# A change to a kernel

A Trainium2 kernel in Tile for eight cores. Each change is traced through the code before it is run; then its result is given, and at the end why.

## The inputs

From the reference program:

~~~python
kernel_name = 'mk_macaron_d1_jaxref_r8_884b83'
~~~

The reference program's inputs, by name, type and shape, before any split over the cores:

~~~text
L0_attn_hidden_states: bfloat16 [8, 512, 128]
L0_attn_Wq: bfloat16 [128, 128]
L0_attn_bq: bfloat16 [128]
L0_attn_Wk: bfloat16 [128, 128]
L0_attn_bk: bfloat16 [128]
L0_attn_Wv: bfloat16 [128, 128]
L0_attn_bv: bfloat16 [128]
L0_attn_Wo: bfloat16 [128, 128]
L0_attn_bo: bfloat16 [128]
L0_attn_memory_keys: bfloat16 [1, 4096, 128]
L0_attn_memory_values: bfloat16 [1, 4096, 128]
L0_attn_memory_age: bfloat16 [1, 4096]
L0_ffn_gate_w: bfloat16 [8, 128]
L0_ffn_expert_bias: bfloat16 [8]
L0_ffn_w_up: bfloat16 [8, 176, 128]
L0_ffn_w_down: bfloat16 [8, 128, 176]
L0_ffn_shared_w_up: bfloat16 [176, 128]
L0_ffn_shared_w_down: bfloat16 [128, 176]
~~~

## The kernel

This version passes the check below. Lines that stand in the diff are not repeated here, as marked.

~~~python
import concourse.tile as tile
from concourse import bass, mybir
from concourse.masks import make_identity
F32 = mybir.dt.float32
BF = mybir.dt.bfloat16
ACTF = mybir.ActivationFunctionType
ALU = mybir.AluOpType
AX = mybir.AxisListType
P = 128
NT = 4
D = 128
NU = 14
MC = 32
SCALE = 128.0 ** -0.5
def input_shard_spec():
    return {"L0_attn_hidden_states": (("core_a", "core_b", "hbm"), None, None)}
# ... lines 17 to 22 stand in the diff
        tc.sbuf_pool(name="work", bufs=2) as wk,
        tc.psum_pool(name="ps", bufs=1) as ps,
    ):
        xt = cst.tile([P, NT, D], BF, name="xt")
        nc.sync.dma_start(out=xt[:], in_=x_in[0].rearrange("(p t) d -> p t d", p=P))
        wuA = cst.tile([P, 8, D], BF, name="wuA")
# ... lines 29 to 345 stand in the diff
                cc.remote_dma_broadcast_einops(ev[i][:].rearrange("p r t d -> p r (t d)"), o3[i][:].rearrange("p t d -> p (t d)"),
                                               remote_sem=cc.sems[i], repeat="R p f -> S p R f")
            for i in range(len(groups)):
                cc.wait_inc(cc.sems[i], 16, acquire=[ev[i][:]])
        of = out.rearrange("r (p t) d -> p r t d", p=P)
        for i, (t0, n) in enumerate(groups):
            nc.sync.dma_start(out=of[:, :, t0:t0 + n, :], in_=ev[i][:])
~~~

## The check

Each version is built for the chip and then run in the instruction-level simulator with its race detector on. The run must end, and the outputs must be finite and agree with the reference within bounds. A version can fail by a data race, a semaphore race, a deadlock, NaN or inf, wrong values, a read of memory that it has not written, or a refusal by the build. The simulator fills memory that was never written with NaN and refuses most reads of bytes that still belong to an earlier tile. Tile gives a tile its slot at its first write; tiles of one tag take their slots in the order in which the code first writes them, while other ready work may be reordered; a deadlock over slots is found when the kernel is built.

## Change 1, to the kernel above

~~~diff
--- before.py
+++ after.py
@@ -17,6 +17,7 @@
 def kernel(tc, ins, outs):
     nc = tc.nc
     out = outs[0]
+    groups = [(0, 2), (2, 2)]
     x_in = ins["L0_attn_hidden_states"]
     with (
         tc.sbuf_pool(name="const", bufs=1) as cst,
@@ -29,317 +30,468 @@
         nc.scalar.dma_start(out=wuA[:], in_=ins["L0_ffn_w_up"][:, 0:128, :].rearrange("e h d -> h e d"))
         gw = cst.tile([8, D], BF, name="gw")
         nc.sync.dma_start(out=gw[:], in_=ins["L0_ffn_gate_w"][:, :])
-        eb = cst.tile([P, 8], BF, name="eb")
-        nc.sync.dma_start(out=eb[:], in_=ins["L0_ffn_expert_bias"][:].unsqueeze(0).to_broadcast([P, 8]))
+        wsu = cst.tile([88, 2, D], BF, name="wsu")
+        nc.sync.dma_start(out=wsu[:], in_=ins["L0_ffn_shared_w_up"].rearrange("(p c) d -> p c d", c=2))
         wuB = cst.tile([P, 4, D], BF, name="wuB")
         nc.gpsimd.memset(wuB[:], 0.0)
         wu2 = ins["L0_ffn_w_up"][:, 128:176, :].rearrange("(k a) h d -> a h k d", a=2)
         for a in range(2):
             nc.scalar.dma_start(out=wuB[64 * a:64 * a + 48, :, :], in_=wu2[a])
-        wsu = cst.tile([88, 2, D], BF, name="wsu")
-        nc.sync.dma_start(out=wsu[:], in_=ins["L0_ffn_shared_w_up"].rearrange("(p c) d -> p c d", c=2))
         wd = cst.tile([P, 8, 176], BF, name="wd")
-        nc.scalar.dma_start(out=wd[:], in_=ins["L0_ffn_w_down"].rearrange("e d h -> d e h"))
+        nc.sync.dma_start(out=wd[:], in_=ins["L0_ffn_w_down"].rearrange("e d h -> d e h"))
         wsd = cst.tile([P, 176], BF, name="wsd")
-        nc.sync.dma_start(out=wsd[:], in_=ins["L0_ffn_shared_w_down"][:, :])
-        wq = cst.tile([P, D], BF, name="wq")
-        nc.sync.dma_start(out=wq[:], in_=ins["L0_attn_Wq"][:, :])
-        bq = cst.tile([P, 1], BF, name="bq")
-        nc.sync.dma_start(out=bq[:], in_=ins["L0_attn_bq"][:].unsqueeze(1))
+        nc.scalar.dma_start(out=wsd[:], in_=ins["L0_ffn_shared_w_down"][:, :])
+        eb = cst.tile([P, 8], BF, name="eb")
+        nc.scalar.dma_start(out=eb[:], in_=ins["L0_ffn_expert_bias"][:].unsqueeze(0).to_broadcast([P, 8]))
         kk = cst.tile([P, MC, D], BF, name="kk")
         nc.sync.dma_start(out=kk[:], in_=ins["L0_attn_memory_keys"][0].rearrange("(p c) d -> p c d", c=MC))
+        wq = cst.tile([P, D], BF, name="wq")
+        bq = cst.tile([P, 1], BF, name="bq")
         wo = cst.tile([P, D], BF, name="wo")
-        nc.sync.dma_start(out=wo[:], in_=ins["L0_attn_Wo"][:, :])
         bo = cst.tile([P, D], BF, name="bo")
-        nc.sync.dma_start(out=bo[:], in_=ins["L0_attn_bo"][:].unsqueeze(0).to_broadcast([P, D]))
         vv = cst.tile([P, MC, 130], BF, name="vv")
-        nc.gpsimd.memset(vv[:, :, 128:130], 1.0)
         nc.sync.dma_start(out=vv[:, :, 0:128], in_=ins["L0_attn_memory_values"][0].rearrange("(p c) d -> p c d", c=MC))
         ident = cst.tile([P, P], BF, name="ident")
         make_identity(nc, ident[:])
+        nc.gpsimd.dma_start(out=wq[:], in_=ins["L0_attn_Wq"][:, :])
+        nc.gpsimd.dma_start(out=wo[:], in_=ins["L0_attn_Wo"][:, :])
+        nc.gpsimd.dma_start(out=bq[:], in_=ins["L0_attn_bq"][:].unsqueeze(1))
+        nc.gpsimd.dma_start(out=bo[:], in_=ins["L0_attn_bo"][:].unsqueeze(0).to_broadcast([P, D]))
+        junk = cst.tile([P, 512], BF, name="junk")
         mhalf = cst.tile([P, NT], F32, name="mhalf")
-        nc.vector.memset(mhalf[:], -0.5)
         avgm = cst.tile([P, P], BF, name="avgm")
-        nc.vector.memset(avgm[:], -SCALE / P)
         cen = cst.tile([P, P], BF, name="cen")
-        nc.gpsimd.tensor_scalar(out=cen[:], in0=ident[:], scalar1=-1.0 / P, scalar2=None, op0=ALU.add)
         ones = cst.tile([P, P], BF, name="ones")
-        nc.vector.memset(ones[:], 1.0)
         selk = cst.tile([64, 9], BF, name="selk")
-        nc.vector.tensor_tensor(out=selk[:], in0=ident[0:64, 0:9], in1=ident[0:64, 9:18], op=ALU.add)
-        nc.vector.tensor_tensor(out=selk[:], in0=selk[:], in1=ident[0:64, 32:41], op=ALU.add)
-        nc.vector.tensor_tensor(out=selk[:], in0=selk[:], in1=ident[0:64, 41:50], op=ALU.add)
         sel = cst.tile([64, 9, P], BF, name="sel")
-        nc.gpsimd.tensor_copy(sel[:], selk[:].unsqueeze(2).to_broadcast([64, 9, P]))
-        rgx = {}
-        for nm in ("f0", "f1", "g0", "g1"):
-            rgx[nm] = cst.tile([P, 2, 2, 32], BF, name="rgx" + nm)
-            nc.gpsimd.memset(rgx[nm][:], 0.0)
-        def mm(o, l, r, start=True, stop=True):
-            nc.tensor.matmul(out=o, lhsT=l, rhs=r, start=start, stop=stop, skip_group_check=True)
-        def tpose(o, i, n=P):
-            nc.tensor.transpose(o, i, ident[0:n, 0:n])
-        def big(name, shape, dt):
-            return ps.tile(shape, dt, name=name, tag="sc", bufs=2)
-        def small(name, shape, dt):
-            return ps.tile(shape, dt, name=name, tag="up", bufs=2)
         gT = cst.tile([P, 8], BF, name="gT")
         S8 = cst.tile([P, 8], F32, name="S8")
         wuT = cst.tile([P, NU, P], BF, name="wuT")
         wdT = cst.tile([P, NU, D], BF, name="wdT")
         wdB = cst.tile([P, 4, 2, 64], BF, name="wdB")
-        nc.gpsimd.memset(wdB[:], 0.0)
         wqT = cst.tile([P, D], BF, name="wqT")
         woT = cst.tile([P, D], BF, name="woT")
         kT = cst.tile([P, MC, P], BF, name="kT")
-        def prep_gate():
-            t0 = small("ptg", [P, 512], BF)
-            tpose(t0[:, 0:8], gw[:], 8)
-            nc.vector.tensor_copy(gT[:], t0[:, 0:8])
-            t1 = small("pts", [P, 8], F32)
-            mm(t1[:], ones[:], gT[:])
-            nc.vector.tensor_copy(S8[:], t1[:])
-        def prep_up():
-            t1 = big("pt", [P, 16, P], BF)
-            for c in range(8):
-                tpose(t1[:, c, :], wuA[:, c, :])
-            for c in range(4):
-                tpose(t1[:, 8 + c, :], wuB[:, c, :])
-            for c in range(2):
-                tpose(t1[:, 12 + c, 0:88], wsu[:, c, :], 88)
-            nc.scalar.copy(wuT[:, 0:8, :], t1[:, 0:8, :])
-            nc.vector.tensor_copy(wuT[:, 12:14, 0:88], t1[:, 12:14, 0:88])
-            nc.vector.tensor_copy(wuT[:, 8:12, :], t1[:, 8:12, :])
-        def prep_down():
-            nc.vector.tensor_copy(wdB[:, :, :, 0:48], wd[:, :, 128:176].rearrange("d (k a) h -> d k a h", a=2))
-            t1 = big("pt", [P, 16, P], BF)
-            wsdf = wsd[:].rearrange("d (p c) -> d c p", c=2)
-            for c in range(8):
-                tpose(t1[:, c, :], wd[:, c, 0:128])
-            for c in range(4):
-                tpose(t1[:, 8 + c, :], wdB[:, c, :, :].rearrange("d a h -> d (a h)"))
-            for c in range(2):
-                tpose(t1[0:88, 12 + c, :], wsdf[:, c, :])
-            tpose(t1[:, 14, :], wq[:])
-            tpose(t1[:, 15, :], wo[:])
-            nc.scalar.copy(wdT[:, 0:8, :], t1[:, 0:8, :])
-            nc.vector.tensor_copy(wdT[:, 8:12, :], t1[:, 8:12, :])
-            nc.vector.tensor_copy(wdT[0:88, 12:14, :], t1[0:88, 12:14, :])
-            nc.vector.tensor_copy(wqT[:], t1[:, 14, :])
-            nc.vector.tensor_copy(woT[:], t1[:, 15, :])
-        def prep_k():
-            for h in range(2):
-                t1 = big("pt", [P, 16, P], BF)
-                for c in range(16):
-                    tpose(t1[:, c, :], kk[:, h * 16 + c, :])
-                nc.vector.tensor_copy(kT[:, h * 16:h * 16 + 8, :], t1[:, 0:8, :])
-                nc.scalar.copy(kT[:, h * 16 + 8:h * 16 + 16, :], t1[:, 8:16, :])
-        def stats(src, n, nm, rs):
+        shift = cst.tile([P, 1], F32, name="shift")
+        RX1 = cst.tile([P, NT, 2, 32], BF, name="RX1")
+        RX2 = {}
+        for i in range(len(groups)):
+            RX2[i] = cst.tile([P, groups[i][1], 2, 32], BF, name=f"RX2_{i}")
+        V, A, G = nc.vector, nc.scalar, nc.gpsimd
+        def mm(o, l, r, start=True, stop=True):
+            nc.tensor.matmul(out=o, lhsT=l, rhs=r, start=start, stop=stop, skip_group_check=True)
+        def tpose(o, i, n=P):
+            nc.tensor.transpose(o, i, ident[0:n, 0:n])
+        def psum(name, shape, dt, tag):
+            return ps.tile(shape, dt, name=name, tag=tag, bufs=2 if tag in ("sc", "up") else 1)
+        qT = {}
+        x1, x1b, x2, o3 = {}, {}, {}, {}
+        def ln_stats(src, n, nm):
             st = wk.tile([P, n, 6], F32, name="st" + nm, tag="st")
             mv = wk.tile([P, n, 2], F32, name="mv" + nm, tag="mv")
-            for t in range(n):
-                nc.vector.bn_stats(st[:, t, :], src[:, t, :])
-            for t in range(n):
-                nc.vector.bn_aggr(mv[:, t, :], st[:, t, :])
-            nc.gpsimd.tensor_scalar(out=rs, in0=mv[:, :, 1:2], scalar1=1e-5, scalar2=None, op0=ALU.add)
-            nc.gpsimd.tensor_tensor(out=rs, in0=rs, in1=mhalf[:, 0:n].unsqueeze(2), op=ALU.pow)
-            return mv
-        def layernorm_T(src, n, nm):
             rs = wk.tile([P, n, 1], F32, name="rs" + nm, tag="rs")
-            mv = stats(src, n, nm, rs[:])
+            for t in range(n):
+                V.bn_stats(st[:, t, :], src[:, t, :])
+            for t in range(n):
+                V.bn_aggr(mv[:, t, :], st[:, t, :])
+            V.tensor_scalar(out=rs[:], in0=mv[:, :, 1:2], scalar1=1e-5, scalar2=None, op0=ALU.add)
+            G.tensor_tensor(out=rs[:], in0=rs[:], in1=mhalf[:, 0:n].unsqueeze(2), op=ALU.pow)
+            return mv, rs
+        def ln_T(src, n, nm, tag):
+            mv, rs = ln_stats(src, n, nm)
+            yield
             xn = wk.tile([P, n, D], BF, name="xn" + nm, tag="xn")
             for t in range(n):
-                nc.vector.tensor_scalar(out=xn[:, t, :], in0=src[:, t, :], scalar1=mv[:, t, 0:1], scalar2=rs[:, t, :],
-                                        op0=ALU.subtract, op1=ALU.mult)
-            pt = small("xp" + nm, [P, n, P], BF)
+                V.tensor_scalar(out=xn[:, t, :], in0=src[:, t, :], scalar1=mv[:, t, 0:1], scalar2=rs[:, t, :],
+                                op0=ALU.subtract, op1=ALU.mult)
+            yield
+            pt = psum("xp" + nm, [P, n, P], BF, tag)
             for t in range(n):
                 tpose(pt[:, t, :], xn[:, t, :])
             xT = wk.tile([P, n * P], BF, name="xT" + nm, tag="xT")
-            nc.vector.tensor_copy(xT[:].rearrange("p (t k) -> p t k", t=n), pt[:])
-            return xT
-        def ffn(src, n, nm, exact, act_share):
+            V.tensor_copy(xT[:].rearrange("p (t k) -> p t k", t=n), pt[:])
+            yield xT
+        def pre(i):
+            n = groups[i][1]
             N = n * P
-            rg = wk.tile([P, n, 9], F32, name="rg" + nm, tag="rg")
-            RX = rgx[nm]
-            lg = None
-            if exact:
-                pt = small("xp" + nm, [P, n, P], BF)
-                for t in range(n):
-                    tpose(pt[:, t, :], src[:, t, :])
-                xT = wk.tile([P, N], BF, name="xT" + nm, tag="xT")
-                nc.vector.tensor_copy(xT[:].rearrange("p (t k) -> p t k", t=n), pt[:])
-                mv = stats(src, n, nm, rg[:, :, 8:9])
-                xcp = small("xc" + nm, [P, N], F32)
-                mm(xcp[:], cen[:], xT[:])
-                xc = wk.tile([P, N], F32, name="xcs" + nm, tag="xcs")
-                nc.scalar.copy(xc[:], xcp[:])
-            else:
-                xT = layernorm_T(src, n, nm)
-                xc = xT
-            lg = small("lg" + nm, [P, n, 8], F32)
+            nm = f"a{i}"
+            xT = None
+            for xT in ln_T(x1[i], n, nm, "dn"):
+                yield
+            qp = psum("qp" + nm, [P, N], F32, "dn")
+            mm(qp[:], wqT[:], xT[:])
+            qT[i] = wk.tile([P, N], BF, name="qT" + nm, tag="qT")
+            V.tensor_scalar(out=qT[i][:], in0=qp[:], scalar1=bq[:, 0:1], scalar2=None, op0=ALU.add)
+            yield
+        def make_shift(i):
+            sp = psum("smp", [P, 512], F32, "sc")
+            mm(sp[:], qT[i][:, 0:P], kT[:, 0:4, :].rearrange("p a b -> p (a b)"))
+            mx = wk.tile([P, 1], BF, name="mx", tag="mx")
+            V.reduce_max(mx[:], sp[:], axis=AX.X)
+            mp = psum("mp", [P, 1], F32, "dn")
+            mm(mp[:], avgm[:], mx[:])
+            V.tensor_copy(shift[:], mp[:])
+        def att(i):
+            n = groups[i][1]
+            N = n * P
+            nm = f"a{i}"
+            per = 1024 // N
+            S = MC // per
+            av = None
+            prs = {}
+            for s in range(S + 2):
+                if s < S:
+                    sc = psum("sc" + nm, [P, per, N], F32, "sc")
+                    for j in range(per):
+                        mm(sc[:, j, :], kT[:, s * per + j, :], qT[i][:])
+                    prs[s] = wk.tile([P, per, N], BF, name="pr" + nm, tag="pr", bufs=4)
+                    A.activation(out=prs[s][:], in_=sc[:], func=ACTF.Exp, bias=shift[:, 0:1], scale=SCALE)
+                if s >= 2:
+                    if av is None:
+                        av = psum("av" + nm, [P, n, 129], F32, "av")
+                    for j in range(per):
+                        c = (s - 2) * per + j
+                        for t in range(n):
+                            mm(av[:, t, :], prs[s - 2][:, j, t * P:(t + 1) * P], vv[:, c, 0:129], start=(c == 0 and t == 0), stop=(c == MC - 1))
+                yield
+            rc = wk.tile([P, n, 1], F32, name="rc" + nm, tag="rc")
+            V.reciprocal(rc[:], av[:, :, 128:129])
+            mo = wk.tile([P, n, D], BF, name="mo" + nm, tag="mo")
+            V.tensor_tensor(out=mo[:], in0=av[:, :, 0:128], in1=rc[:].to_broadcast([P, n, D]), op=ALU.mult)
+            yield
+            mp2 = psum("mT" + nm, [P, n, P], BF, "dn")
+            for t in range(n):
+                tpose(mp2[:, t, :], mo[:, t, :])
+            moT = wk.tile([P, n, P], BF, name="moT" + nm, tag="moT")
+            V.tensor_copy(moT[:], mp2[:])
+            yield
+            op = psum("op" + nm, [P, n, D], F32, "dn")
+            for t in range(n):
+                mm(op[:, t, :], moT[:, t, :], woT[:])
+            x2[i] = cst.tile([P, n, D], F32, name=f"x2_{i}")
+            V.tensor_tensor(out=x2[i][:], in0=op[:], in1=x1b[i][:], op=ALU.add)
+            yield
+        def gate2(i, act):
+            n = groups[i][1]
+            N = n * P
+            nm = f"g{i}"
+            xT = None
+            for xT in ln_T(x2[i], n, nm, "up"):
+                yield None
+            lg = psum("lg" + nm, [P, n, 8], F32, "up")
             for t in range(n):
                 mm(lg[:, t, :], xT[:, t * P:(t + 1) * P], gT[:])
             th = wk.tile([P, n, 8], F32, name="th" + nm, tag="th")
-            if exact:
-                nl = wk.tile([P, n, 8], F32, name="nl" + nm, tag="nl")
-                for t in range(n):
-                    nc.vector.scalar_tensor_tensor(out=nl[:, t, :], in0=S8[:], scalar=mv[:, t, 0:1], in1=lg[:, t, :],
-                                                   op0=ALU.mult, op1=ALU.subtract)
-                nc.vector.tensor_tensor(out=nl[:], in0=nl[:], in1=rg[:, :, 8:9].to_broadcast([P, n, 8]), op=ALU.mult)
-                nc.scalar.activation(out=th[:], in_=nl[:], func=ACTF.Tanh, scale=-0.5)
-            else:
-                nc.scalar.activation(out=th[:], in_=lg[:], func=ACTF.Tanh, scale=0.5)
+            A.activation(out=th[:], in_=lg[:], func=ACTF.Tanh, scale=0.5)
+            yield None
             sg = wk.tile([P, n, 8], F32, name="sg" + nm, tag="sg")
-            nc.vector.tensor_scalar(out=sg[:], in0=th[:], scalar1=0.5, scalar2=0.5, op0=ALU.mult, op1=ALU.add)
+            V.tensor_scalar(out=sg[:], in0=th[:], scalar1=0.5, scalar2=0.5, op0=ALU.mult, op1=ALU.add)
             bi = wk.tile([P, n, 8], F32, name="bi" + nm, tag="bi")
-            nc.vector.tensor_tensor(out=bi[:], in0=sg[:], in1=eb[:].unsqueeze(1).to_broadcast([P, n, 8]), op=ALU.add)
-            if exact:
-                nc.vector.tensor_tensor(out=sg[:], in0=sg[:], in1=rg[:, :, 8:9].to_broadcast([P, n, 8]), op=ALU.mult)
+            V.tensor_tensor(out=bi[:], in0=sg[:], in1=eb[:].unsqueeze(1).to_broadcast([P, n, 8]), op=ALU.add)
             m8 = wk.tile([P, n, 8], F32, name="m8" + nm, tag="m8")
             for t in range(n):
-                nc.vector.max(out=m8[:, t, :], in_=bi[:, t, :])
-            if exact:
-                for t in range(n):
-                    nc.vector.scalar_tensor_tensor(out=rg[:, t, 0:8], in0=bi[:, t, :], scalar=m8[:, t, 1:2], in1=sg[:, t, :],
-                                                   op0=ALU.is_ge, op1=ALU.mult)
-                rb = rg[:].unsqueeze(2).to_broadcast([P, n, 2, 9])
-                nc.vector.tensor_copy(RX[:, :, :, 0:9], rb)
-                nc.vector.tensor_tensor(out=RX[:, :, :, 9:18], in0=rb, in1=RX[:, :, :, 0:9], op=ALU.subtract)
-            else:
-                for t in range(n):
-                    nc.vector.scalar_tensor_tensor(out=RX[:, t, :, 0:8], in0=bi[:, t, :].unsqueeze(1).to_broadcast([P, 2, 8]),
-                                                   scalar=m8[:, t, 1:2], in1=sg[:, t, :].unsqueeze(1).to_broadcast([P, 2, 8]),
-                                                   op0=ALU.is_ge, op1=ALU.mult)
-            gp = small("gp" + nm, [64, N], BF)
-            for t in range(n):
-                tpose(gp[:, t * P:(t + 1) * P], RX[:, t, :, :].rearrange("p a b -> p (a b)"))
-            gT2 = wk.tile([64, N], BF, name="gT2" + nm, tag="gT2")
-            nc.vector.tensor_copy(gT2[:], gp[:])
-            def bcast(o, e):
-                i = 32 * (e % 2)
-                mm(o, sel[i:i + 32, e, :], gT2[i:i + 32, :])
-            if exact:
-                xs = wk.tile([P, N], BF, name="xs" + nm, tag="xs")
-                b = small("bs" + nm, [P, N], F32)
-                bcast(b[:], 8)
-                nc.vector.tensor_tensor(out=xs[:], in0=b[:], in1=xc[:], op=ALU.mult)
-            else:
-                xs = xT
+                V.max(out=m8[:, t, :], in_=bi[:, t, :])
+            for t in range(n):
+                V.scalar_tensor_tensor(out=RX2[i][:, t, :, 0:8], in0=bi[:, t, :].unsqueeze(1).to_broadcast([P, 2, 8]),
+                                       scalar=m8[:, t, 1:2], in1=sg[:, t, :].unsqueeze(1).to_broadcast([P, 2, 8]),
+                                       op0=ALU.is_ge, op1=ALU.mult)
+            yield None
+            gp = psum("gp" + nm, [64, N], BF, "up")
+            for t in range(n):
+                tpose(gp[:, t * P:(t + 1) * P], RX2[i][:, t, :, :].rearrange("p a b -> p (a b)"))
+            gr = wk.tile([64, N], BF, name="gr" + nm, tag="gr")
+            V.tensor_copy(gr[:], gp[:])
+            yield (xT[:], xT[:], gr[:])
+        def ffn(nm, n, xs, xc, gr, utag, act_relu, pool_sq, fin):
+            N = n * P
+            U = 512 // N
             xg = wk.tile([P, 8, N], BF, name="xg" + nm, tag="xg")
             h = wk.tile([P, NU, N], BF, name="h" + nm, tag="h")
+            dn = None
+            todo, sqs = [], []
             cnt = [0]
-            def evac(u, lo, rows):
-                r = wk.tile([P, 2, N], BF, name="r" + nm, tag="r", bufs=3)
+            nd = [0]
+            def bcast(o, e):
+                r0 = 32 * (e % 2)
+                mm(o, sel[r0:r0 + 32, e, :], gr[r0:r0 + 32, :])
+            def evac(u, lo, m, rows):
+                r = wk.tile([P, m, N], BF, name="r" + nm, tag="r", bufs=4)
                 k = cnt[0]
                 cnt[0] += 1
-                if act_share and k % 2 == 0:
-                    nc.scalar.activation(out=r[0:rows], in_=u[0:rows], func=ACTF.Relu)
+                on_act = k in act_relu
+                if on_act:
+                    A.activation(out=r[0:rows], in_=u[0:rows], func=ACTF.Relu)
                 else:
-                    nc.vector.tensor_scalar(out=r[0:rows], in0=u[0:rows], scalar1=0.0, scalar2=None, op0=ALU.max)
-                nc.vector.tensor_tensor(out=h[0:rows, lo:lo + 2, :], in0=r[0:rows], in1=r[0:rows], op=ALU.mult)
-            us = small("us" + nm, [P, 2, N], F32)
+                    V.tensor_scalar(out=r[0:rows], in0=u[0:rows], scalar1=0.0, scalar2=None, op0=ALU.max)
+                def sq():
+                    (G if k in pool_sq else V).tensor_tensor(out=h[0:rows, lo:lo + m, :], in0=r[0:rows], in1=r[0:rows], op=ALU.mult)
+                if on_act or k in pool_sq:
+                    sqs.append(sq)
+                else:
+                    sq()
+                todo.append((lo, m, rows))
+            def flush_sq():
+                while sqs:
+                    sqs.pop(0)()
+            def downs(keep):
+                nonlocal dn
+                while len(todo) > keep:
+                    lo, m, rows = todo.pop(0)
+                    if dn is None:
+                        dn = psum("dn" + nm, [P, n, D], F32, "dn")
+                    for c in range(lo, lo + m):
+                        for t in range(n):
+                            mm(dn[:, t, :], h[0:rows, c, t * P:(t + 1) * P], wdT[0:rows, c, :], start=(nd[0] == 0), stop=(nd[0] == NU * n - 1))
+                            nd[0] += 1
+            if xs is None:
+                xst = wk.tile([P, N], BF, name="xs" + nm, tag="xs")
+                b = psum("bs" + nm, [P, N], F32, "up")
+                bcast(b[:], 8)
+                V.tensor_tensor(out=xst[:], in0=b[:], in1=xc, op=ALU.mult)
+                xs = xst[:]
+            Q = 8 // (2 * U)
+            def scale(q):
+                E0 = 2 * U * q
+                xq = xg[:, E0:E0 + 2 * U, :].rearrange("p (j i) n -> p i j n", i=2)
+                bt = [psum(f"b{k}" + nm, [P, U, N], F32, "up") for k in range(2)]
+                for j in range(U):
+                    for k in range(2):
+                        bcast(bt[k][:, j, :], E0 + 2 * j + k)
+                for k in range(2):
+                    V.tensor_tensor(out=xq[:, k], in0=bt[k][:], in1=xc.unsqueeze(1).to_broadcast([P, U, N]), op=ALU.mult)
+            scale(0)
+            us = psum("us" + nm, [P, 2, N], F32, utag)
             for c in range(2):
-                mm(us[0:88, c, :], wuT[:, 12 + c, 0:88], xs[:])
-            evac(us, 12, 88)
-            for q in range(2):
-                bt = [small(f"b{q}{i}" + nm, [P, 2, N], F32) for i in range(2)]
-                for j in range(2):
-                    for i in range(2):
-                        bcast(bt[i][:, j, :], 4 * q + 2 * j + i)
-                xq = xg[:, 4 * q:4 * q + 4, :].rearrange("p (j i) n -> p i j n", i=2)
-                for i in range(2):
-                    nc.vector.tensor_tensor(out=xq[:, i], in0=bt[i][:], in1=xc[:].unsqueeze(1).to_broadcast([P, 2, N]), op=ALU.mult)
-                for c in range(4 * q, 4 * q + 4, 2):
-                    u = small("u" + nm, [P, 2, N], F32)
-                    for k in range(2):
+                mm(us[0:88, c, :], wuT[:, 12 + c, 0:88], xs)
+            evac(us, 12, 2, 88)
+            yield
+            for q in range(Q):
+                E0 = 2 * U * q
+                for c in range(E0, E0 + 2 * U, U):
+                    u = psum("u" + nm, [P, U, N], F32, utag)
+                    for k in range(U):
                         mm(u[:, k, :], wuT[:, c + k, :], xg[:, c + k, :])
-                    evac(u, c, P)
-                u = small("v" + nm, [P, 2, N], F32)
-                for k in range(2):
-                    m = 2 * q + k
+                    flush_sq()
+                    evac(u, c, U, P)
+                    downs(2)
+                    yield
+                if q + 1 < Q:
+                    scale(q + 1)
+                u = psum("v" + nm, [P, U, N], F32, utag)
+                for k in range(U):
+                    m = E0 // 2 + k
                     for a in range(2):
                         mm(u[64 * a:64 * a + 64, k, :], wuT[:, 8 + m, 64 * a:64 * a + 64], xg[:, 2 * m + a, :])
-                evac(u, 8 + 2 * q, P)
-            dn = ps.tile([P, n, D], F32, name="dn" + nm, tag="dn", bufs=1)
-            order = [12, 13, 0, 1, 2, 3, 8, 9, 4, 5, 6, 7, 10, 11]
-            for j, c in enumerate(order):
-                rows = 88 if c >= 12 else P
-                for t in range(n):
-                    mm(dn[:, t, :], h[0:rows, c, t * P:(t + 1) * P], wdT[0:rows, c, :], start=(j == 0 and t == 0), stop=(j == NU - 1))
-            return dn
-        shift = cst.tile([P, 1], F32, name="shift")
-        def attn(x1, n, nm, make_shift):
-            N = n * P
-            xT = layernorm_T(x1, n, nm)
-            qp = small("qp" + nm, [P, N], F32)
-            mm(qp[:], wqT[:], xT[:])
-            qT = wk.tile([P, N], BF, name="qT" + nm, tag="qT")
-            nc.vector.tensor_scalar(out=qT[:], in0=qp[:], scalar1=bq[:, 0:1], scalar2=None, op0=ALU.add)
-            if make_shift:
-                sp = big("smp", [P, 512], F32)
-                mm(sp[:], qT[:, 0:P], kT[:, 0:4, :].rearrange("p a b -> p (a b)"))
-                mx = wk.tile([P, 1], BF, name="mx", tag="mx")
-                nc.vector.reduce_max(mx[:], sp[:], axis=AX.X)
-                mp = small("mp", [P, 1], F32)
-                mm(mp[:], avgm[:], mx[:])
-                nc.vector.tensor_copy(shift[:], mp[:])
-            av = ps.tile([P, n, 129], F32, name="av" + nm, tag="av", bufs=1)
-            per = 1024 // N
-            for s in range(MC // per):
-                sc = big("sc" + nm, [P, per, N], F32)
-                for j in range(per):
-                    mm(sc[:, j, :], kT[:, s * per + j, :], qT[:])
-                pr = wk.tile([P, per, N], BF, name="pr" + nm, tag="pr", bufs=3)
-                nc.scalar.activation(out=pr[:], in_=sc[:], func=ACTF.Exp, bias=shift[:, 0:1], scale=SCALE)
-                for j in range(per):
-                    c = s * per + j
-                    for t in range(n):
-                        mm(av[:, t, :], pr[:, j, t * P:(t + 1) * P], vv[:, c, 0:129], start=(c == 0 and t == 0), stop=(c == MC - 1))
-            rc = wk.tile([P, n, 1], F32, name="rc" + nm, tag="rc")
-            nc.vector.reciprocal(rc[:], av[:, :, 128:129])
-            mo = wk.tile([P, n, D], BF, name="mo" + nm, tag="mo")
-            nc.vector.tensor_tensor(out=mo[:], in0=av[:, :, 0:128], in1=rc[:].to_broadcast([P, n, D]), op=ALU.mult)
-            mp2 = ps.tile([P, n, P], BF, name="mT" + nm, tag="av", bufs=1)
-            for t in range(n):
-                tpose(mp2[:, t, :], mo[:, t, :])
-            moT = wk.tile([P, n, P], BF, name="moT" + nm, tag="moT")
-            nc.vector.tensor_copy(moT[:], mp2[:])
-            op = ps.tile([P, n, D], F32, name="op" + nm, tag="av", bufs=1)
-            for t in range(n):
-                mm(op[:, t, :], moT[:, t, :], woT[:])
-            return op
-        groups = [(0, 2), (2, 2)]
-        x1 = {}
-        x1b = {}
-        x2 = {}
-        o3 = {}
-        def run_ffn1(i):
+                flush_sq()
+                evac(u, 8 + E0 // 2, U, P)
+                downs(2)
+                yield
+            flush_sq()
+            while todo:
+                downs(len(todo) - 1)
+                if todo:
+                    yield
+            fin(dn)
+            yield
+        def fin1(i):
             t0, n = groups[i]
-            dn = ffn(xt[:, t0:t0 + n, :], n, f"f{i}", True, i == 0)
-            x1[i] = cst.tile([P, n, D], F32, name=f"x1_{i}")
-            nc.vector.scalar_tensor_tensor(out=x1[i][:], in0=dn[:], scalar=0.5, in1=xt[:, t0:t0 + n, :], op0=ALU.mult, op1=ALU.add)
-            x1b[i] = cst.tile([P, n, D], F32, name=f"x1b_{i}")
-            nc.gpsimd.tensor_tensor(out=x1b[i][:], in0=x1[i][:], in1=bo[:].unsqueeze(1).to_broadcast([P, n, D]), op=ALU.add)
-        def run_attn(i):
-            t0, n = groups[i]
-            op = attn(x1[i], n, f"a{i}", i == 0)
-            x2[i] = cst.tile([P, n, D], F32, name=f"x2_{i}")
-            nc.vector.tensor_tensor(out=x2[i][:], in0=op[:], in1=x1b[i][:], op=ALU.add)
-        def run_ffn2(i):
-            t0, n = groups[i]
-            dn = ffn(x2[i], n, f"g{i}", False, i == 1)
-            o3[i] = cst.tile([P, n, D], BF, name=f"o3_{i}")
-            nc.vector.scalar_tensor_tensor(out=o3[i][:], in0=dn[:], scalar=0.5, in1=x2[i][:], op0=ALU.mult, op1=ALU.add)
-        prep_gate()
-        prep_up()
-        prep_down()
-        run_ffn1(0)
-        prep_k()
-        run_ffn1(1)
-        run_attn(0)
-        run_attn(1)
-        run_ffn2(0)
-        run_ffn2(1)
+            def f(dn):
+                x1[i] = cst.tile([P, n, D], F32, name=f"x1_{i}")
+                V.scalar_tensor_tensor(out=x1[i][:], in0=dn[:], scalar=0.5, in1=xt[:, t0:t0 + n, :], op0=ALU.mult, op1=ALU.add)
+                x1b[i] = cst.tile([P, n, D], F32, name=f"x1b_{i}")
+                G.tensor_tensor(out=x1b[i][:], in0=x1[i][:], in1=bo[:].unsqueeze(1).to_broadcast([P, n, D]), op=ALU.add)
+            return f
+        def fin2(i):
+            n = groups[i][1]
+            def f(dn):
+                o3[i] = cst.tile([P, n, D], BF, name=f"o3_{i}")
+                V.scalar_tensor_tensor(out=o3[i][:], in0=dn[:], scalar=0.5, in1=x2[i][:], op0=ALU.mult, op1=ALU.add)
+            return f
+        def run(*gens):
+            live = [list(g) if isinstance(g, tuple) else [g, 1] for g in gens]
+            while live:
+                for g in list(live):
+                    for _ in range(g[1]):
+                        try:
+                            next(g[0])
+                        except StopIteration:
+                            live.remove(g)
+                            break
+        def step(g, k=1):
+            for _ in range(k):
+                try:
+                    next(g)
+                except StopIteration:
+                    return
+        ET = mybir.EngineType
+        with tc.manual_schedule(engines={ET.PE, ET.Activation, ET.DVE, ET.Pool}):
+            V.memset(junk[:], 1.0)
+            V.memset(mhalf[:], -0.5)
+            V.memset(avgm[:], -SCALE / P)
+            V.memset(ones[:], 1.0)
+            V.memset(RX1[:], 0.0)
+            G.memset(wdB[:], 0.0)
+            for i in RX2:
+                G.memset(RX2[i][:], 0.0)
+            G.memset(vv[:, :, 128:130], 1.0)
+            V.tensor_tensor(out=selk[:], in0=ident[0:64, 0:9], in1=ident[0:64, 9:18], op=ALU.add)
+            V.tensor_scalar(out=cen[:], in0=ident[:], scalar1=-1.0 / P, scalar2=None, op0=ALU.add)
+            V.tensor_tensor(out=selk[:], in0=selk[:], in1=ident[0:64, 32:41], op=ALU.add)
+            V.tensor_tensor(out=selk[:], in0=selk[:], in1=ident[0:64, 41:50], op=ALU.add)
+            A.copy(sel[:], selk[:].unsqueeze(2).to_broadcast([64, 9, P]))
+            wm = psum("wm", [P, 512], F32, "dn")
+            for k in range(4):
+                mm(wm[:], junk[:, 0:P], junk[:])
+            xp = psum("xp", [P, NT, P], BF, "up")
+            for t in range(NT):
+                tpose(xp[:, t, :], xt[:, t, :])
+            mv, rs = None, None
+            st = wk.tile([P, NT, 6], F32, name="st1", tag="st1")
+            mv = wk.tile([P, NT, 2], F32, name="mv1", tag="mv1")
+            rg = wk.tile([P, NT, 9], F32, name="rg1", tag="rg1")
+            for t in range(NT):
+                V.bn_stats(st[:, t, :], xt[:, t, :])
+            for t in range(NT):
+                V.bn_aggr(mv[:, t, :], st[:, t, :])
+            V.tensor_scalar(out=rg[:, :, 8:9], in0=mv[:, :, 1:2], scalar1=1e-5, scalar2=None, op0=ALU.add)
+            G.tensor_tensor(out=rg[:, :, 8:9], in0=rg[:, :, 8:9], in1=mhalf[:].unsqueeze(2), op=ALU.pow)
+            xT1 = cst.tile([P, NT * P], BF, name="xT1")
+            V.tensor_copy(xT1[:].rearrange("p (t k) -> p t k", t=NT), xp[:])
+            t0 = psum("ptg", [P, 512], BF, "up")
+            tpose(t0[:, 0:8], gw[:], 8)
+            V.tensor_copy(gT[:], t0[:, 0:8])
+            xcp = psum("xcp", [P, NT * P], F32, "av")
+            mm(xcp[:], cen[:], xT1[:])
+            xc1 = cst.tile([P, NT * P], F32, name="xc1")
+            A.copy(xc1[:], xcp[:])
+            t1 = psum("pts", [P, 8], F32, "up")
+            mm(t1[:], ones[:], gT[:])
+            V.tensor_copy(S8[:], t1[:])
+            lg = psum("lg1", [P, NT, 8], F32, "up")
+            for t in range(NT):
+                mm(lg[:, t, :], xT1[:, t * P:(t + 1) * P], gT[:])
+            nl = wk.tile([P, NT, 8], F32, name="nl1", tag="nl1")
+            V.tensor_tensor(out=nl[:], in0=S8[:].unsqueeze(1).to_broadcast([P, NT, 8]), in1=mv[:, :, 0:1].to_broadcast([P, NT, 8]), op=ALU.mult)
+            V.tensor_tensor(out=nl[:], in0=lg[:], in1=nl[:], op=ALU.subtract)
+            rsb = rg[:, :, 8:9].to_broadcast([P, NT, 8])
+            pu = psum("pu", [P, 16, P], BF, "sc")
+            for c in range(8):
+                tpose(pu[:, c, :], wuA[:, c, :])
+            for c in range(2):
+                tpose(pu[:, 12 + c, 0:88], wsu[:, c, :], 88)
+            for c in range(4):
+                tpose(pu[:, 8 + c, :], wuB[:, c, :])
+            V.tensor_tensor(out=nl[:], in0=nl[:], in1=rsb, op=ALU.mult)
+            th = wk.tile([P, NT, 8], F32, name="th1", tag="th1")
+            A.activation(out=th[:], in_=nl[:], func=ACTF.Tanh, scale=0.5)
+            A.copy(wuT[:, 0:8, :], pu[:, 0:8, :])
+            sg = wk.tile([P, NT, 8], F32, name="sg1", tag="sg1")
+            V.tensor_scalar(out=sg[:], in0=th[:], scalar1=0.5, scalar2=0.5, op0=ALU.mult, op1=ALU.add)
+            bi = wk.tile([P, NT, 8], F32, name="bi1", tag="bi1")
+            V.tensor_tensor(out=bi[:], in0=sg[:], in1=eb[:].unsqueeze(1).to_broadcast([P, NT, 8]), op=ALU.add)
+            V.tensor_tensor(out=sg[:], in0=sg[:], in1=rsb, op=ALU.mult)
+            m8 = wk.tile([P, NT, 8], F32, name="m81", tag="m81")
+            for t in range(NT):
+                V.max(out=m8[:, t, :], in_=bi[:, t, :])
+            V.tensor_tensor(out=bi[:], in0=bi[:], in1=m8[:, :, 1:2].to_broadcast([P, NT, 8]), op=ALU.is_ge)
+            V.tensor_tensor(out=rg[:, :, 0:8], in0=bi[:], in1=sg[:], op=ALU.mult)
+            rb = rg[:].unsqueeze(2).to_broadcast([P, NT, 2, 9])
+            V.tensor_copy(RX1[:, :, :, 0:9], rb)
+            V.tensor_tensor(out=RX1[:, :, :, 9:18], in0=rb, in1=RX1[:, :, :, 0:9], op=ALU.subtract)
+            gp = psum("gp1", [64, NT * P], BF, "up")
+            for t in range(NT):
+                tpose(gp[:, t * P:(t + 1) * P], RX1[:, t, :, :].rearrange("p a b -> p (a b)"))
+            gr1 = cst.tile([64, NT * P], BF, name="gr1")
+            V.tensor_copy(gr1[:], gp[:])
+            V.tensor_copy(wuT[:, 12:14, 0:88], pu[:, 12:14, 0:88])
+            V.tensor_copy(wuT[:, 8:12, :], pu[:, 8:12, :])
+            G.tensor_copy(wdB[:, :, :, 0:48], wd[:, :, 128:176].rearrange("d (k a) h -> d k a h", a=2))
+            def prep_down():
+                pd = psum("pd", [P, 16, P], BF, "sc")
+                wsdf = wsd[:].rearrange("d (p c) -> d c p", c=2)
+                for c in range(8):
+                    tpose(pd[:, c, :], wd[:, c, 0:128])
+                A.copy(wdT[:, 0:8, :], pd[:, 0:8, :])
+                for c in range(2):
+                    tpose(pd[0:88, 12 + c, :], wsdf[:, c, :])
+                for c in range(4):
+                    tpose(pd[:, 8 + c, :], wdB[:, c, :, :].rearrange("d a h -> d (a h)"))
+                V.tensor_copy(wdT[0:88, 12:14, :], pd[0:88, 12:14, :])
+                V.tensor_copy(wdT[:, 8:12, :], pd[:, 8:12, :])
+            def prep_k():
+                tq = psum("ptq", [P, 2, P], BF, "av")
+                tpose(tq[:, 0, :], wq[:])
+                tpose(tq[:, 1, :], wo[:])
+                A.copy(wqT[:], tq[:, 0, :])
+                A.copy(woT[:], tq[:, 1, :])
+                for hh in range(2):
+                    pk = psum("pk", [P, 16, P], BF, "sc")
+                    for k in range(2):
+                        for c in range(8):
+                            tpose(pk[:, 8 * k + c, :], kk[:, hh * 16 + 8 * k + c, :])
+                        o = kT[:, hh * 16 + 8 * k:hh * 16 + 8 * k + 8, :]
+                        if k == 0:
+                            V.tensor_copy(o, pk[:, 0:8, :])
+                        else:
+                            A.copy(o, pk[:, 8:16, :])
+                        yield
+            def f1(i, utag, act_relu, pool_sq):
+                t0, n = groups[i]
+                cs = slice(t0 * P, (t0 + n) * P)
+                return ffn(f"f{i}", n, None, xc1[:, cs], gr1[:, cs], utag, act_relu, pool_sq, fin1(i))
+            ALL = set(range(20))
+            g0 = f1(0, "up", ALL, {1, 4})
+            step(g0, 1)
+            prep_down()
+            run(g0, (prep_k(), 1))
+            p0 = pre(0)
+            f1b = f1(1, "up", {0, 1, 2}, {1, 4})
+            run(p0, (f1b, 1)) if False else None
+            step(p0, 1)
+            step(f1b, 1)
+            step(p0, 1)
+            step(f1b, 1)
+            step(p0, 2)
+            make_shift(0)
+            step(f1b, 1)
+            a0 = att(0)
+            step(a0, 1)
+            for k in range(5):
+                step(a0, 1)
+                step(f1b, 2)
+            step(f1b, 20)
+            p1 = pre(1)
+            for k in range(4):
+                step(a0, 1)
+                step(p1, 1)
+            a1 = att(1)
+            step(a1, 2)
+            step(a0, 20)
+            z0 = None
+            gg = gate2(0, None)
+            for k in range(20):
+                try:
+                    z0 = next(gg) or z0
+                except StopIteration:
+                    break
+                if k % 2:
+                    step(a1, 1)
+            f2a = ffn("g0", groups[0][1], z0[0], z0[1], z0[2], "up", {0}, {1, 4}, fin2(0))
+            for k in range(4):
+                step(a1, 1)
+                step(f2a, 2)
+            step(a1, 20)
+            gg = gate2(1, None)
+            z1 = None
+            for k in range(20):
+                try:
+                    z1 = next(gg) or z1
+                except StopIteration:
+                    break
+                step(f2a, 1)
+            step(f2a, 30)
+            f2b = ffn("g1", groups[1][1], z1[0], z1[1], z1[2], "sc", ALL, {1, 4}, fin2(1))
+            step(f2b, 40)
         ev = [cst.tile([P, 8, n, D], BF, name=f"ev{i}") for i, (t0, n) in enumerate(groups)]
         with tc.collective(replica_groups=[list(range(8))], shared_outs=[e[:] for e in ev], sems=len(groups)) as cc:
             for i in range(len(groups)):
~~~

### Trace

1. Hunks, in diff order.
 - `groups` moves to the top of the kernel.
 - Loads: `wsu`, `wd`, `wsd`, `eb` change order or queue; `wq`, `wo`, `bq`, `bo` go to the gpsimd queue. New constants are `junk`, `shift`, `RX1` and `RX2`.
 - PSUM goes through `psum(...)`: tags `sc` and `up` have 2 slots, `dn` and `av` have 1.
 - LayerNorm, attention, gate and ffn become generators. Squares are deferred through `sqs`, down-projections through `todo`.
 - The first gate handles all four token tiles at once, with the sign of `nl` flipped.
 - All compute sits in `tc.manual_schedule(engines={PE, Activation, DVE, Pool})`, ordered by `step` and `run`.

2. Is PSUM too small? `sc` holds at most `[P,16,P]` BF, 4096 bytes or 2 banks, times 2 slots: 4 banks. `up` holds at most `[P,2,256]` F32, 2048 bytes, times 2: 2 banks. `dn` and `av` reach 2048 bytes (`wm`, `xcp`): 1 bank each. The sum is 8, exactly the eight banks per partition.

3. Is the flipped gate still right? `nl` becomes `lg - S8*mean`, then is scaled by `rsb`; Tanh now takes `scale=0.5` where it took -0.5 on the negated value. The signs cancel. `S8` comes from `mm(t1[:], ones[:], gT[:])`, with `ones` memset earlier in the block. `lg` is the only PSUM input of its subtract.

4. Are the padding bytes of RX written? `V.memset(RX1[:], 0.0)` and `G.memset(RX2[i][:], 0.0)` precede the partial writes, so the transposes see no stale bytes. `vv[:, :, 128:130]` is memset to 1.0 and is disjoint from the DMA columns 0:128. `pd[0:88, 12:14]` and `pu[:, 12:14, 0:88]` are read only where they were transposed.

5. Can two row tiles meet in one bank? `bcast` uses rows 0 or 32 by `e % 2`. In `scale`, `e = E0 + 2*j + k` with E0 even, so `bt[0]` receives only row tile 0 and `bt[1]` only row tile 32. The Trainium skill's PSUM page warns of different row tiles in one bank; here each has its own tile.

6. Can a down matmul read `h` before its deferred square is issued? Each step calls `flush_sq()`, then `evac`, then `downs(2)`. The two newest `todo` entries stay back, and older ones had their squares flushed. At the end `flush_sq()` precedes the remaining `downs`. Closed.

7. Does `dn` accumulate properly? Only `nd == 0` has start. The PSUM page of the Trainium skill says `first_mm` clears the bits over the whole bank and written quadrants, so the t=1 columns overwrite first and then add. The count is 14*2 = 28 matmuls, and stop falls on index 27, matching `NU * n - 1`.

8. Next come slots under the fixed order. With the four engines in manual order, a new tile can start only if no accessor of the slot's previous owner is queued behind its first write on the same engine, or behind work that needs the new tile. The `up` tiles are written and read inside one generator step (`u` by `evac`, `bt` inside `scale`, gate tiles before their yield), so interleaving does not split them. `pr` has 4 slots and at most 3 are live. In `sc`, `pu` is last read before `prep_down`, and `pk` is finished before `make_shift`.

9. Tag `dn` has one slot, and the accumulator in `ffn` lives across yields, from the first pop in `downs` until `fin(dn)`. With N = 256: U = 2, Q = 8//4 = 2. Steps of one ffn:
 - step 1: `us`, todo 1.
 - step 2: c=0, todo 2; nothing popped.
 - step 3: c=2, todo 3, one popped: `dn` is first written.
 - steps 4 to 7: v, c=4, c=6, v; todo stays at 2 after each.
 - step 8: `downs(len(todo) - 1)` pops one, one is left, yield.
 - step 9: pops the last, then `fin(dn)`.
 So an ffn needs 9 steps to give `dn` back.

10. Is the first phase safe? `f1(0)` runs to its end in `run(g0, (prep_k(), 1))`. `f1b` has done 2 steps when `step(p0, 2)` uses `dn` for `xp` and `qp` and `make_shift` uses it for `mp`; its own `dn` first appears in its step 3, after those. During the five rounds `a0` takes attention steps 2 to 6, which touch only `sc` and `av`. `step(f1b, 20)` finishes it before `p1` takes `dn`. This part closes.

11. Steps of one `att`: per = 4, S = 8, so s = 0..9 give steps 1 to 10; step 11 makes `mo`; step 12 writes `mT` in tag `dn`; step 13 writes `op` in tag `dn`. `a0` has 6 steps, then 4 beside `p1`, then `step(a0, 20)` runs 11 to 13, with no ffn open. `a1` has done 2 by then, neither of them touching `av`, which is first written at s = 2.

12. The second phase. `gate2(0)` yields 6 times: stats, xn, xT, th, RX, tuple. `step(a1, 1)` runs at k = 1, 3, 5, bringing `a1` to 5. Then `for k in range(4): step(a1, 1); step(f2a, 2)` brings `a1` to 9 and `f2a` to 8. By step 9, `f2a` at 8 still has `todo = [(10, 2, 128)]` and has not called `fin`. The tile `dng0` is live.

13. The next line is `step(a1, 20)`. It runs step 10, step 11, then step 12: `mp2 = psum("mT" + nm, ..., "dn")` followed by `tpose(mp2[:, t, :], ...)` on PE. The only `dn` slot belongs to `dng0`. Its last four matmuls and the DVE read in `fin2(0)` are issued at `f2a` step 9, reached only in the later `gate2(1)` loop through `step(f2a, 1)`. In PE order, the `mTa1` transposes precede those matmuls. The transposes wait for the release of `dng0`; the release needs matmuls queued behind the transposes. That is a cycle.

14. Could reordering break the cycle? The last f2a matmuls depend on nothing from `a1`, so a free scheduler could pull them forward, but the block names PE in `manual_schedule`, which takes that freedom away. The rest of the code (`f2b` on `sc` and `up`, the unchanged broadcast of `o3` into `ev`) shows no earlier fault; `z1` and `x2[1]` are produced before use.

15. Weighing: arithmetic, layouts and bank use close. The single `dn` slot is asked for by `mTa1` one ffn step before `dng0` is given back, and this follows from fixed counts on every timing. The forecast is a deadlock over that slot, found when the kernel is built. The remaining doubt is how strictly the manual order is kept.

Verdict before the run: it deadlocks (chance of passing: 5 in 100).

### Result

The version deadlocked.

~~~text
concourse.bass_interp.DeadlockException: Deadlock detected!
Tile mTa1_956 (needed by I-957, InstMatmult from kernel.py::84) is waiting for a slot of tag 'dn' of pool 'ps' (bufs=1); all of that tag's slots are held by dng0_860.
If the tiles on a line above must be live at the same time, raise bufs= for their tag or give some of them another tag.
Core 0, ins I-958, InstMatmult from kernel.py::84 deadlocked waiting for instruction I-957, InstMatmult from kernel.py::84 to start in instruction I-958
Core 0, ins I-960, InstTensorCopy from kernel.py::166 deadlocked waiting for instruction I-958, InstMatmult from kernel.py::84 to complete in instruction I-960
Core 0, ins I-960, InstTensorCopy from kernel.py::166 deadlocked waiting for instruction I-957, InstMatmult from kernel.py::84 to complete in instruction I-960
Core 0, ins I-962, InstMatmult from kernel.py::82 deadlocked waiting for instruction I-960, InstTensorCopy from kernel.py::166 to complete in instruction I-962
Core 0, ins I-962, InstMatmult from kernel.py::82 deadlocked waiting for instruction I-957, InstMatmult from kernel.py::84 to start in instruction I-962
Core 0, ins I-962, InstMatmult from kernel.py::82 deadlocked waiting for instruction I-958, InstMatmult from kernel.py::84 to start in instruction I-962
Core 0, ins I-963, InstMatmult from kernel.py::82 deadlocked waiting for instruction I-960, InstTensorCopy from kernel.py::166 to complete in instruction I-963
Core 0, ins I-963, InstMatmult from kernel.py::82 deadlocked waiting for instruction I-962, InstMatmult from kernel.py::82 to start in instruction I-963
Core 0, ins I-965, InstTensorTensor from kernel.py::172 deadlocked waiting for instruction I-962, InstMatmult from concourse/ker
~~~

## Trying a fix

Step 13 of the trace found it: `mTa1_956` (I-957) waits for the one `dn` slot, held by `dng0_860`, which `f2a` frees at its ninth step. One more `step(f2a, 1)` before `step(a1, 20)` issues `fin2(0)` first; the `dn` count stays at 1.

~~~diff
--- before.py
+++ after.py
@@ -481,4 +481,5 @@
                 step(a1, 1)
                 step(f2a, 2)
+            step(f2a, 1)
             step(a1, 20)
             gg = gate2(1, None)
~~~

Four rounds give `f2a` 8 steps; the added one is the ninth, with the last four down matmuls and `fin2(0)`. `mTa1` and `opa1` then find `dn` free, and `dng1` comes later still. PSUM stays at 8 banks. The later `step(f2a, ...)` calls meet an exhausted generator, which `step` catches. The other tags recount clean. What remains is a race or value fault that the deadlock hid. Chance of passing: 88 in 100.

The patched version passed the check.

The run confirms that `f2a`'s ninth step before `step(a1, 20)` removes the wait, and shows no race or value fault behind it; the patched version was not run on a chip. The patch cures the fault for the check. It moves that step out of the `gate2(1)` loop. The tags of `mT` and `op` are another place to mend. "meet an exhausted generator" is false of the first later call: `f2a` still stands at its last yield then.

## Why change 1 failed

Under `manual_schedule` the named engines keep code order, so a tile in a one-slot tag can never start if an access to the slot's previous owner is queued behind its first write on the same engine, or behind work that needs the new tile. Here the `mTa1` transposes stand before the last four matmuls into `dng0` on PE. The cycle rests on that block and on `bufs=2 if tag in ("sc", "up") else 1`. Before the change, `mT` and `op` used tag `av`, and `run_attn(1)` ended before `run_ffn2(0)` began.

On a chip. The build stops while the instructions are being ordered, so no program exists and nothing reaches a chip.

The trace in hindsight. The forecast was right, by the true cause. Steps 9, 11, 12 and 13 decided it, and their counts recompute. The patched version bears them out: one more `f2a` step was enough.

Step 10 is false in "`step(f1b, 20)` finishes it": `f1b` enters the rounds at 3 and gains 2 per round, so its step 9 falls in the third round, and that line does nothing. Step 6 is false in "Each step calls `flush_sq()`": ffn step 1 calls neither `flush_sq()` nor `downs`. Step 1 is false where it counts `shift` among the new constants: the older kernel already had that tile, and the diff only moves it. Its "All compute" also leaves out `make_identity` and the memset of `wuB`, which stand before the block. Step 14 leaves out that `f2b` also takes `dn`, for `dng1`; it does so only after `f2a` has ended. None of these changes the finding.

Step 14 rested on the meaning of `manual_schedule`, whose definition is not printed; the message agrees with it. The doubt about how strictly that order is kept is settled for this case. No second fault was named, and the passing run showed none.

To carry over. When generators are interleaved by hand under a fixed engine order, count for each tag the step at which a generator first writes its tile and the step of its last access, and check that no more tiles are open at once than the tag has slots. A request beyond that deadlocks when the access that would free a slot is queued behind it, or behind work that needs the new tile.
